# A change to a kernel

A Trainium2 kernel in raw Bass. Each change is traced through the code before it is run; then its result is given, and at the end why.

## The inputs

From the reference program:

~~~python
kernel_name = 'mk_macaron_d1_jaxref_r4_484ca6'
~~~

The reference program's inputs, by name, type and shape:

~~~text
L0_attn_x: float32 [32, 512, 256]
L0_attn_Wq: float32 [256, 256]
L0_attn_Wk: float32 [256, 256]
L0_attn_Wv: float32 [256, 256]
L0_attn_Wf: float32 [256, 256]
L0_attn_g_norm_w: float32 [64]
L0_attn_Wo: float32 [256, 256]
L0_ffn_m1: float32 [256, 64]
L0_ffn_m2: float32 [64, 16, 64]
L0_ffn_mb: float32 [16, 64]
L0_ffn_w1: float32 [256, 16, 64]
L0_ffn_w2: float32 [64, 16, 256]
L0_ffn_b2: float32 [256]
~~~

## The kernel

This version passes the check below. Parts that the changes do not touch are left out, as marked.

~~~python
from contextlib import ExitStack
import concourse.bass as bass
from concourse import mybir
P = 128
BLOCK = 32
class Tile:
    def __init__(self, n0, base, tiles, i=None, unroll=2):
        self.n = n0 if i is None else i * unroll + n0
        self.row = self.n - base
        self.slot = n0 % 2
        self.half = n0 // 2 if i is None else i * (unroll // 2) + n0 // 2
        self.ring = n0 % 4
        self.chunk = (n0 - base) % 4
        self.quarter = n0 // 4 if i is None else i * (unroll // 4) + n0 // 4
        self.seq = (n0 - base) // 4 if i is None else i * (unroll // 4) + (n0 - base) // 4
        self.last = base + tiles
    def has(self, lag):
        return not isinstance(self.n, int) or 0 <= self.n - lag < self.last
def after(eng, sem, tile, lag=0):
    if tile.has(lag):
        eng.wait_ge(sem, tile.n + (1 - lag))
def after_dma(eng, sems, tile, lag=0):
    if tile.has(lag):
        eng.wait_ge(sems[tile.slot], tile.half * 16 + 16 * (1 - lag // 2))
def after_ring_dma(eng, sems, tile, lag=0):
    if tile.has(lag):
        back, ring = divmod(tile.ring - lag, 4)
        eng.wait_ge(sems[ring], tile.quarter * 16 + 16 * (1 + back))
def after_moves(eng, sems, tile, lag=0):
    if tile.has(lag):
        eng.wait_ge(sems[tile.slot], (tile.half * 16 + 16 * (1 - lag // 2)) * (P // BLOCK))
class Phase:
    def __init__(self, stages, tiles, base, unroll, longest_lag, starts_at, opening=None, closing=None):
        self.stages = [(*entry, 0)[:3] for entry in stages]
        self.tiles, self.base, self.unroll, self.starts_at = tiles, base, unroll, starts_at
# ... lines 36 to 62 left out
def build(nc, a, out, tiles, d_model, d_ff, d2, d_low, heads):
    f32, f16, bf16 = mybir.dt.float32, mybir.dt.float16, mybir.dt.bfloat16
    ALU = mybir.AluOpType
    ACT = mybir.ActivationFunctionType
    AX = mybir.AxisListType
    KD = d_model // P
    KF = d_ff // P
    GROUPS = d_ff // d2
    BANK = 512
    EPS = 1e-5
    S_LOW = 64.0
    S_UP = 64.0
    S_DOWN = 16.0
    FFN_SCALE = 0.5 / (S_UP * S_DOWN)
    FLOOR = -3.0e38
    FAR_BELOW = -(2.0 ** 40)
    S_ATT = 64.0
    HD = d_model // heads
    PAIRS = d_model // P
    CHUNKS = 4
    GATE = 1.0 / 8.0
    QK_SCALE = float(HD) ** -0.5
    MIDDLE = P // 2
    ctx = ExitStack()
    with ctx:
        def sb(name, shape, dt=f32):
            return ctx.enter_context(nc.sbuf_tensor(name, shape, dt))
        def sem(name):
            return ctx.enter_context(nc.semaphore(name))
        def pair(name):
            return [sem(f"{name}0"), sem(f"{name}1")]
        def four(name):
            return [sem(f"{name}{r}") for r in range(4)]
        banks = ctx.enter_context(nc.psum_tensor("banks", [P, 8 * BANK], f32))
        def bank(first, count=1):
            return banks[:, first * BANK:(first + count) * BANK]
# ... lines 99 to 140 left out
        MASKS = 5 + P // HD
# ... lines 142 to 160 left out
            def load(self, sp, t, src_t):
                after(sp, self.centred, t, lag=2)
                sp.dma_start(self.x[:, t.slot], src_t[t.row]).then_inc(self.loaded[t.slot], 16)
# ... lines 164 to 171 left out
            def aggregate(self, dve, t):
                if isinstance(t.n, int):
                    after(dve, self.stats_made, t)
                nc.vector.bn_aggr(self.moments[:, t.slot], self.stats_sb[:, t.slot]).then_inc(self.moments_made, 1)
# ... lines 176 to 191 left out
            def turn_blocks(self, dve, t):
                after(dve, self.normed, t)
                after(dve, self.low_made, t, lag=2)
                nc.vector.transpose(self.blocks[:, t.slot], self.xn[:, t.slot]).then_inc(self.blocks_turned, 1)
            def move_blocks(self, sp, t):
                after(sp, self.blocks_turned, t)
                for b in range(P // BLOCK):
                    rows = slice(b * BLOCK, (b + 1) * BLOCK)
                    sp.dma_start(self.xT[:, t.slot, :, rows], self.blocks[rows, t.slot]
                                 ).then_inc(self.moved[t.slot], 16)
            def high(self, act, t, read):
                after_moves(act, self.moved, t)
                after(act, read, t, lag=4)
                nc.scalar.activation(self.xT_hl[:, t.ring, 0], self.xT[:, t.slot], ACT.Copy
                                     ).then_inc(self.high_made, 1)
            def low(self, pool, t):
                after(pool, self.high_made, t)
                nc.gpsimd.tensor_tensor(self.xT_hl[:, t.ring, 1], self.xT[:, t.slot],
                                        self.xT_hl[:, t.ring, 0], ALU.subtract).then_inc(self.low_made, 1)
        norm = Norm("ffn", x_in)
        norm2 = Norm("att", x_out)
        with ExitStack() as staging:
            def st(name, shape, dt=f32):
                return staging.enter_context(nc.sbuf_tensor(name, shape, dt))
# ... lines 216 to 228 left out
            def moved_rows(w):
                return w.rearrange("(q k d) n -> q d k n", k=KD, d=BLOCK)
            def load_low_rank_in(sp):
                for q in range(P // BLOCK):
                    for h in range(2):
                        sp.dma_start(m1_f[q:P:P // BLOCK, :, h * d_low:(h + 1) * d_low], moved_rows(a["m1"])[q]
                                     ).then_inc(loaded["m1"], 16)
# ... lines 236 to 303 left out
            def round_low_rank(act):
                nc.scalar.preload_act_table_set("natural_log_exp_and_others")
                act.wait_ge(loaded["m1"], 32 * P // BLOCK)
                nc.scalar.activation(m1_hl[:, 0], m1_f[:, :, :], ACT.Copy, scale=S_LOW).then_inc(highs_made, 1)
                act.wait_ge(loaded["m2"], 32)
                nc.scalar.activation(m2_high2[:, :], m2_f[:, :], ACT.Copy, scale=S_LOW).then_inc(highs_made, 1)
            def round_up(act):
                act.wait_ge(loaded["w1"], 16 * P // BLOCK)
                nc.scalar.activation(w1_hl[:, 0], w1_f[:, :, :], ACT.Copy, scale=S_UP).then_inc(highs_made, 1)
            def round_down(act):
                act.wait_ge(loaded["w2"], 32)
                nc.scalar.activation(w2_hl[:, 0], w2_f[:, :, :], ACT.Copy, scale=S_DOWN).then_inc(highs_made, 1)
                act.wait_ge(loaded["b2"], 16)
                nc.scalar.activation(half_b2[:, :], b2_f[:, :], ACT.Copy, scale=0.5).then_inc(highs_made, 1)
            def round_attention(act):
                act.wait_ge(loaded["wqkfv"], 64 * P // BLOCK)
                nc.scalar.activation(wqkfv_hl[:, 0], wqkfv_f[:, :, :, :].rearrange("p k n d -> p k (n d)"),
                                     ACT.Copy, scale=S_ATT).then_inc(highs_made, 1)
                act.wait_ge(wo_scaled, 1)
                nc.scalar.activation(wo_hl[:, 0], wo_f[:, :, :], ACT.Copy, scale=S_ATT).then_inc(highs_made, 1)
            def set_ffn_consts(dve):
                nc.vector.memset(step[:, :, :], 0.0).then_inc(consts_set, 1)
                nc.vector.memset(m2_low_mb[d_low:P, :], 0.0).then_inc(consts_set, 1)
                nc.vector.memset(low_h1[d_low:P, :, :], S_LOW).then_inc(consts_set, 1)
            def rest_of_low_rank_in(dve):
                dve.wait_ge(highs_made, 1)
                nc.vector.scalar_tensor_tensor(m1_hl[:, 1], m1_f[:, :, :], S_LOW, m1_hl[:, 0],
                                               ALU.mult, ALU.subtract).then_inc(lows_made, 1)
            def first_parts_of_bias(dve):
                dve.wait_ge(loaded["mb"], 16)
                nc.vector.tensor_scalar(mb_parts[:, 0], mb_f[:, :], S_LOW, None, ALU.mult).then_inc(mb_chain, 1)
                dve.wait_ge(mb_chain, 1)
                nc.vector.scalar_tensor_tensor(mb_rest[:, 0], mb_f[:, :], S_LOW, mb_parts[:, 0],
                                               ALU.mult, ALU.subtract).then_inc(mb_chain, 1)
# ... lines 338 to 348 left out
            def rest_of_up(dve):
                dve.wait_ge(highs_made, 3)
                nc.vector.scalar_tensor_tensor(w1_hl[:, 1], w1_f[:, :, :], S_UP, w1_hl[:, 0],
                                               ALU.mult, ALU.subtract).then_inc(lows_made, 1)
            def rest_of_down(dve):
                dve.wait_ge(highs_made, 4)
                nc.vector.scalar_tensor_tensor(w2_hl[:, 1], w2_f[:, :, :], S_DOWN, w2_hl[:, 0],
                                               ALU.mult, ALU.subtract).then_inc(lows_made, 1)
            def scale_out_weights(dve):
                dve.wait_ge(loaded["wo"], 16 * P // BLOCK)
                dve.wait_ge(loaded["g"], 16 * KD * P // BLOCK)
                nc.vector.tensor_tensor(wo_f[:, :, :], wo_f[:, :, :], g_f[:, :, :].broadcast_to([P, KD, d_model]),
                                        ALU.mult).then_inc(wo_scaled, 1)
# ... lines 362 to 369 left out
        def three(dst, left, right, blocks):
            last = None
            for k in range(blocks):
                for lp, rp in ((0, 0), (0, 1), (1, 0)):
                    last = nc.tensor.matmul(dst, left(lp, k), right(rp, k), start=(k == 0 and lp == rp),
                                            stop=(k == blocks - 1 and lp == 1))
            return last
        def first_only(prepare, eng):
            def stage(t):
                if isinstance(t.n, int) and t.n == 0:
                    prepare(eng)
            return stage
        def ffn_phase(src, dst, base, starts_at, low_ps, res_ps, projected=None):
            src_t = src.rearrange("(t p) d -> t p d", p=P)
            dst_t = dst.rearrange("(t p) d -> t p d", p=P)
            UNROLL, LONGEST_LAG = (4 if projected is not None else 8), 4
            D = d_model
            PER_BANK = BANK // P
# ... lines 388 to 390 left out
            def is_first(t):
                return isinstance(t.n, int) and t.row == 0
            def on_sync(sp):
                def load_residual(t):
                    after(sp, out_made, t, lag=2)
                    sp.dma_start(x_res[:, t.slot], src_t[t.row]).then_inc(res_loaded[t.slot], 16)
                def store(t):
                    after(sp, out_made, t)
                    sp.dma_start(dst_t[t.row], x_out[:, t.slot]).then_inc(out_stored[t.slot], 16)
                def store_projected(t):
                    after(sp, vf_scaled, t)
                    after(sp, swish_made, t)
                    sp.dma_start(projected[t.row], qkvf_out[:, t.slot, 0:3]).then_inc(qkvf_stored[t.slot], 16)
                def store_gates(t):
                    after(sp, S["gate_low"], t)
                    sp.dma_start(gates_by_tile[t.row], gates_out[:, t.ring]).then_inc(gates_stored[t.ring], 16)
                def begin():
                    if in_first:
                        load_low_rank_in(sp)
                    else:
                        for s in range(2):
                            sp.wait_ge(att_stored[s], 16 * 16)
# ... lines 413 to 432 left out
                def add_bias(t):
                    if is_first(t):
                        pool.wait_ge(highs_made, 5)
                    after_dma(pool, res_loaded, t)
                    nc.gpsimd.tensor_tensor(x_res[:, t.slot], x_res[:, t.slot], half_b2[:, :],
                                            ALU.add).then_inc(res_biased, 1)
                stages = [(add_bias, -1), (lambda t: norm.low(pool, t), 3), (lambda t: norm.centre(pool, t), 5)]
                def gate_low(t):
                    after(pool, S["gate_high"], t)
                    high_low = halves_of(gates_out[:, t.ring])
                    nc.gpsimd.tensor_tensor(high_low[:, 1], logsig[:, t.slot], high_low[:, 0], ALU.subtract
                                            ).then_inc(S["gate_low"], 1)
# ... lines 445 to 451 left out
                def mid_high(t):
                    after(act, mid_picked, t)
                    after(act, res_done, t, lag=2)
                    nc.scalar.activation(midT_hl[:, t.slot, 0], mid_ps[t.slot], ACT.Relu
                                         ).then_inc(mid_high_made, 1)
                def low_high(t):
                    after(act, low_done, t)
                    after(act, logits_done, t, lag=2)
                    nc.scalar.activation(low_hl[:, t.slot], low_ps, ACT.Copy).then_inc(low_high_made, 1)
                    nc.scalar.activation(low_h1[0:d_low, t.slot], low_ps[0:d_low, :],
                                         ACT.Copy).then_inc(low_h1_made, 1)
                def swish(t):
                    nc.scalar.preload_act_table_set("silu_and_others")
                    after(act, qk_projected, t)
                    nc.scalar.activation(qkvf_out[:, t.slot, 0:2], qkvf_ps[:, :].rearrange("p (n d) -> p n d", n=2),
                                         ACT.Silu, scale=1.0 / S_ATT).then_inc(swish_made, 1)
                    nc.scalar.preload_act_table_set("natural_log_exp_and_others")
# ... lines 469 to 479 left out
                def gate_high(t):
                    after(act, S["gate_logsig"], t)
                    after_ring_dma(act, gates_stored, t, lag=4)
                    nc.scalar.activation(gates_out[:, t.ring, 1], logsig[:, t.slot], ACT.Exp, scale=GATE)
                    nc.scalar.activation(halves_of(gates_out[:, t.ring])[:, 0], logsig[:, t.slot], ACT.Copy
                                         ).then_inc(S["gate_high"], 1)
                def scale_vf(t):
                    after(act, vf_projected, t)
                    after_dma(act, qkvf_stored, t, lag=2)
                    after(act, S["gate_logsig"], t, lag=2)
                    nc.scalar.activation(qkvf_out[:, t.slot, 2:4], qkvf_ps[:, :].rearrange("p (n d) -> p n d", n=2),
                                         ACT.Copy, scale=1.0 / S_ATT).then_inc(vf_scaled, 1)
                high = (lambda t: norm.high(act, t, mid_picked), 3)
                if in_first:
                    stages = [high, (first_only(round_up, act), 3), (lambda t: norm2.high(act, t, qk_projected), -4),
                              (mid_high, 0), (scale_vf, -5), (low_high, 2), (first_only(round_down, act), 2),
                              (swish, -5), (gate_softplus, -5), (gate_high, -6),
                              (first_only(round_attention, act), -1)]
                    return Phase(stages, tiles, base, UNROLL, LONGEST_LAG, starts_at,
                                 lambda: round_low_rank(act))
                return Phase([(low_high, 2), high, (mid_high, 0)], tiles, base, UNROLL, LONGEST_LAG, starts_at)
            def on_vector(dve):
                groups = runmax[:, :].rearrange("p (g d) -> p g d", g=GROUPS)
                def first_max(t):
                    if is_first(t) and in_first:
                        dve.wait_ge(ident_made, 2)
                        dve.wait_ge(consts_set, 3)
                    after(dve, logits_done, t)
                    nc.vector.tensor_tensor_scan(runmax[:, :], restart[:, :], logits_ps[:, :], FLOOR,
                                                 ALU.add, ALU.max).then_inc(runmax_made, 1)
                def reached(t):
                    after(dve, runmax_made, t)
                    nc.vector.tensor_tensor(step[:, :, 1:d2 + 1], groups,
                                            groups[:, :, d2 - 1:d2].broadcast_to([P, GROUPS, d2]),
                                            ALU.is_equal).then_inc(step_made, 1)
                def reject(t):
                    after(dve, step_made, t)
                    after(dve, mid_picked, t, lag=2)
                    nc.vector.tensor_tensor(
                        unpicked[:, t.slot].rearrange("p (g d) -> p g d", g=GROUPS),
                        step[:, :, 0:d2], step[:, :, 1:d2 + 1],
                        ALU.is_ge).then_inc(unpicked_made, 1)
                def mid_low(t):
                    after(dve, mid_high_made, t)
                    nc.vector.scalar_tensor_tensor(midT_hl[:, t.slot, 1], mid_ps[t.slot], 0.0,
                                                   midT_hl[:, t.slot, 0], ALU.max,
                                                   ALU.subtract).then_inc(mid_low_made, 1)
                def low_low(t):
                    after(dve, low_high_made, t)
                    nc.vector.tensor_tensor(low_hl[d_low:P, t.slot], low_ps[d_low:P, :],
                                            low_hl[d_low:P, t.slot], ALU.subtract).then_inc(low_low_made, 1)
                def finish(t):
                    after(dve, res_done, t)
                    after(dve, res_biased, t)
                    after_dma(dve, out_stored, t, lag=2)
                    if in_first:
                        after(dve, norm2.centred, t, lag=2)
                    nc.vector.scalar_tensor_tensor(x_out[:, t.slot],
                                                   res_ps, FFN_SCALE,
                                                   x_res[:, t.slot], ALU.mult, ALU.add).then_inc(out_made, 1)
                def blocks_of_x1(t):
                    after(dve, norm.stats_made, t, lag=-8)
                    after(dve, norm2.stats_made, t, lag=-1)
                    norm2.turn_blocks(dve, t)
                def gate_logsig(t):
                    after(dve, S["gate_ln"], t)
                    after(dve, S["gate_low"], t, lag=2)
                    nc.vector.scalar_tensor_tensor(logsig[:, t.slot], qkvf_out[:, t.slot, 3], 0.0, lnone[:, t.slot],
                                                   ALU.min, ALU.subtract).then_inc(S["gate_logsig"], 1)
                if in_first:
                    stages = [(finish, -2), (gate_logsig, -6), (lambda t: norm.stats(dve, t), 5),
                              (lambda t: norm2.stats(dve, t, out_made), -2), (blocks_of_x1, -3),
                              (lambda t: norm.aggregate(dve, t), 5), (lambda t: norm2.aggregate(dve, t), -2),
                              (first_only(rest_of_low_rank_in, dve), 5), (first_only(first_parts_of_bias, dve), 5),
                              (lambda t: norm.turn_blocks(dve, t), 4), (first_only(rest_of_low_rank_out, dve), 4),
                              (first_only(rest_of_up, dve), 3), (mid_low, 0), (low_low, 2), (first_max, 1),
                              (reached, 1), (reject, 1), (first_only(rest_of_down, dve), 1),
                              (first_only(scale_out_weights, dve), 0), (first_only(rest_of_attention, dve), -2)]
                    return Phase(stages, tiles, base, UNROLL, LONGEST_LAG, starts_at,
                                 lambda: set_ffn_consts(dve))
                stages = [(finish, -2), (lambda t: norm.stats(dve, t), 5), (low_low, 2), (first_max, 1),
                          (reached, 1), (lambda t: norm.aggregate(dve, t), 5),
                          (lambda t: norm.turn_blocks(dve, t), 4), (reject, 1), (mid_low, 0)]
                return Phase(stages, tiles, base, UNROLL, LONGEST_LAG, starts_at)
            def on_tensor(pe):
                def mask_logits(t):
                    if is_first(t) and in_first:
                        pe.wait_ge(highs_made, 2)
                        pe.wait_ge(lows_made, 2)
                        pe.wait_ge(mb_rows_placed, 16)
                        pe.wait_ge(consts_set, 3)
                    elif is_first(t):
                        pe.wait_ge(S["T_made"], tiles)
                        pe.wait_ge(S["state_sum_made"], tiles // CHUNKS * (CHUNKS - 1))
                    after(pe, low_low_made, t)
                    after(pe, low_h1_made, t)
                    after(pe, runmax_made, t, lag=1)
                    for c in range(2):
                        cols = slice(c * BANK, (c + 1) * BANK)
                        nc.tensor.matmul(logits_ps[:, cols], low_hl[:, t.slot], m2_high2[:, cols],
                                         start=True, stop=False)
                        last = nc.tensor.matmul(logits_ps[:, cols], low_h1[:, t.slot], m2_low_mb[:, cols],
                                                start=False, stop=True)
                    last.then_inc(logits_done, 1)
                def up(t):
                    if is_first(t) and in_first:
                        pe.wait_ge(highs_made, 3)
                        pe.wait_ge(lows_made, 3)
                    elif is_first(t):
                        pe.wait_ge(S["AB_masked"], tiles + 2)
                    elif isinstance(t.n, int) and t.row == 1 and not in_first:
                        pe.wait_ge(S["logit_made"], tiles)
                        pe.wait_ge(S["decay_col_made"], tiles // CHUNKS * (CHUNKS - 1))
                        pe.wait_ge(S["PtT_made"], tiles)
                    after(pe, mid_low_made, t, lag=2)
                    for c in range(KF):
                        cols = slice(c * P, (c + 1) * P)
                        for k in range(KD):
                            for wp, xp in ((0, 0), (0, 1), (1, 0)):
                                nc.tensor.matmul(mid_ps[t.slot][:, cols], w1_hl[:, wp, k, cols],
                                                 xT_hl[:, t.ring, xp, k],
                                                 start=(c % PER_BANK == 0 and k == 0 and wp == xp),
                                                 stop=False, skip_group_check=True)
                def pick(t):
                    if is_first(t) and in_first:
                        pe.wait_ge(ident_made, 1)
                    after(pe, unpicked_made, t)
                    for c in range(KF):
                        cols = slice(c * P, (c + 1) * P)
                        last = nc.tensor.matmul(mid_ps[t.slot][:, cols], unpicked[:, t.slot, cols],
                                                far_ident[:, :], start=False, stop=True,
                                                skip_group_check=True)
                    last.then_inc(mid_picked, 1)
                def low_rank(t):
                    if is_first(t) and in_first:
                        pe.wait_ge(highs_made, 1)
                        pe.wait_ge(lows_made, 1)
                    elif is_first(t):
                        pe.wait_ge(S["expG_made"], tiles)
                        pe.wait_ge(S["decay_rows_made"], tiles // CHUNKS * (CHUNKS - 1))
                    after(pe, norm.low_made, t)
                    after(pe, low_low_made, t, lag=1)
                    after(pe, low_h1_made, t, lag=1)
                    if in_first:
                        after(pe, out_made, t, lag=4)
                    three(low_ps, lambda p, k: m1_hl[:, p, k], lambda p, k: xT_hl[:, t.ring, p, k],
                          KD).then_inc(low_done, 1)
                def down(t):
                    if is_first(t) and in_first:
                        pe.wait_ge(highs_made, 4)
                        pe.wait_ge(lows_made, 4)
                    elif is_first(t):
                        pe.wait_ge(S["o_raw_made"], tiles)
                        pe.wait_ge(S["att_res_added"], tiles)
                    after(pe, mid_low_made, t)
                    after(pe, out_made, t, lag=1)
                    if in_first:
                        after(pe, low_h1_made, t, lag=-3)
                        after(pe, low_low_made, t, lag=-3)
                    three(res_ps,
                          lambda p, k: midT_hl[:, t.slot, p, k], lambda p, k: w2_hl[:, p, k],
                          KF).then_inc(res_done, 1)
                def project_qk(t):
                    after(pe, vf_scaled, t)
                    x1T = norm2.xT_hl
                    for a in range(PAIRS):
                        cols = slice(a * P, (a + 1) * P)
                        three(qkvf_ps[:, cols], lambda p, k: wqkfv_hl[:, p, k, cols],
                              lambda p, k: x1T[:, t.ring, p, k], KD)
                    three(qkvf_ps[:, D:2 * D], lambda p, k: x1T[:, t.ring, p, k],
                          lambda p, k: wqkfv_hl[:, p, k, D:2 * D], KD).then_inc(qk_projected, 1)
                def project_vf(t):
                    if is_first(t):
                        pe.wait_ge(highs_made, 6)
                        pe.wait_ge(lows_made, 5)
                    after(pe, norm2.low_made, t)
                    after(pe, swish_made, t, lag=1)
                    three(qkvf_ps[:, :], lambda p, k: norm2.xT_hl[:, t.ring, p, k],
                          lambda p, k: wqkfv_hl[:, p, k, 2 * D:4 * D], KD).then_inc(vf_projected, 1)
                if in_first:
                    stages = [(up, 0), (pick, 0), (project_vf, -5), (low_rank, 2), (mask_logits, 1),
                              (project_qk, -5), (down, -1)]
                else:
                    stages = [(mask_logits, 1), (low_rank, 2), (up, 0), (pick, 0), (down, -1)]
                return Phase(stages, tiles, base, UNROLL, LONGEST_LAG, starts_at)
            return on_sync, on_gpsimd, on_scalar, on_vector, on_tensor
        def attention_phase(src, projected, dst, starts_at):
            src_t = src.rearrange("(t p) d -> t p d", p=P)
            dst_t = dst.rearrange("(t p) d -> t p d", p=P)
            base, UNROLL, LONGEST_LAG = 0, 4, 6
            D = d_model
            fb = sb
            bank_G, bank_T, bank_state, bank_pair = bank(0), bank(1), bank(2), bank(3, 2)
            bank_logits, bank_PtT, bank_o = bank(5), bank(6), bank(7)
            L_ps, col_ps = bank_logits[:, 0:D], bank_logits[:, D:D + PAIRS]
            o_ps, out_ps = bank_o[:, 0:D], bank_o[:, D:2 * D]
            PtT_ps = bank_PtT[:, 0:D]
            G_ps, decay_ps = bank_G[:, 0:D], bank_G[:, D:2 * D]
            pair_ps = bank_pair[:, :].rearrange("p (z b c) -> p z b c", z=2, b=2)
            qkv = fb("qkv", [P, 4, 3, D])
            gates = fb("gates", [P, 4, 2, D])
            mixed = fb("mixed", [P, 4, 1, D])
            expG = fb("expG", [P, 4, D])
            expnG = fb("expnG", [P, 2, D])
            decay_rows = fb("decay_rows", [P, 4, D])
            decay_own = fb("decay_own", [P, 4, D])
            decay_col = fb("decay_col", [P, 4, PAIRS])
            St = fb("St", [P, 4, D])
            kT_StT = fb("kT_StT", [P, 4, 2, PAIRS, P])
            PtT = fb("PtT", [P, 2, PAIRS, P])
            masked = fb("masked", [P, 2, 2, 2, PAIRS * P])
            logit = fb("logit", [P, 2, D])
            minus_top = fb("minus_top", [P, 2, heads])
            prob = fb("prob", [P, 2, D])
            total = fb("total", [P, 2, heads])
            inv_total = fb("inv_total", [P, 2, heads])
            Pt = fb("Pt", [P, 2, D])
            state = fb("state", [P, 2, 2, PAIRS, P])
            state_sum = fb("state_sum", [P, 2, PAIRS, P])
            o_raw = fb("o_raw", [P, 2, D])
            o_sq = fb("o_sq", [P, 2, D])
            o_sum = fb("o_sum", [P, 2, heads])
            o_sum_eps = fb("o_sum_eps", [P, 2, heads])
            o_rms = fb("o_rms", [P, 2, heads])
            o_norm = fb("o_norm", [P, 2, D])
            o_blocks = fb("o_blocks", [P, 2, D])
            oT_32 = fb("oT_32", [P, 2, KD, P])
            oT = fb("oT", [P, 2, 2, KD, P], f16)
            o_moved = pair("o_moved")
            gates_loaded, mixed_loaded, qkv_loaded = four("gates_loaded"), four("mixed_loaded"), four("qkv_loaded")
            mixed_rows = gates_d[MIDDLE:tiles * P - MIDDLE].rearrange("(t p) n d -> t p n d", p=P)
            res_loaded, x_res, x_out = pair("att_res_loaded"), att_x_res, att_x_out
            def heads_of(ap):
                return ap.rearrange("p (h m) -> p h m", h=heads)
            def pairs_of(ap):
                return ap.rearrange("p (a c) -> p a c", a=PAIRS)
            def per_head(ap):
                return ap.rearrange("p (h a) -> p h a", a=1).broadcast_to([P, heads, HD])
            LATER = range(1, CHUNKS)
            EARLIER = range(0, CHUNKS - 1)
            def after_chunk(eng, sem, t, counted, lag=0):
                chunk = (t.chunk - lag) % CHUNKS
                if chunk in counted and t.has(lag):
                    seq = t.seq + (t.chunk - lag) // CHUNKS
                    eng.wait_ge(sem, seq * len(counted) + chunk - counted[0] + 1)
            def after_last_chunk(eng, sem, t, counted, lag):
                if (t.chunk - lag) % CHUNKS not in counted:
                    lag += 1
                after_chunk(eng, sem, t, counted, lag)
            def on_sync(sp):
                def load_gates(t):
                    after(sp, S["St_made"], t, lag=4)
                    sp.dma_start(gates[:, t.ring], gates_by_tile[t.row]).then_inc(gates_loaded[t.ring], 16)
                def load_mixed(t):
                    if t.chunk:
                        after_chunk(sp, S["decay_col_done"], t, LATER, lag=4)
                        sp.dma_start(mixed[:, t.ring], mixed_rows[t.row - 1, :, 0:1]
                                     ).then_inc(mixed_loaded[t.ring], 16)
                def load_qkv(t):
                    after(sp, S["o_done"], t, lag=4)
                    sp.dma_start(qkv[:, t.ring], projected[t.row]).then_inc(qkv_loaded[t.ring], 16)
                def load_residual(t):
                    after(sp, S["att_res_added"], t, lag=2)
                    sp.dma_start(x_res[:, t.slot], src_t[t.row]).then_inc(res_loaded[t.slot], 16)
                def store(t):
                    after(sp, S["att_res_added"], t)
                    sp.dma_start(dst_t[t.row], x_out[:, t.slot]).then_inc(att_stored[t.slot], 16)
                def move_o(t):
                    after(sp, S["o_turned"], t)
                    for b in range(P // BLOCK):
                        rows = slice(b * BLOCK, (b + 1) * BLOCK)
                        sp.dma_start(oT_32[:, t.slot, :, rows], o_blocks[rows, t.slot]).then_inc(o_moved[t.slot], 16)
                def begin():
                    for r in range(4):
                        sp.wait_ge(gates_stored[r], 16 * 8)
                    for s in range(2):
                        sp.wait_ge(qkvf_stored[s], 16 * 16)
                        sp.wait_ge(out_stored[s], 16 * 16)
                def finish_stores():
                    for s in range(2):
                        sp.wait_ge(att_stored[s], 16 * tiles // 2)
                return Phase([(load_residual, -4), (load_qkv, 2), (load_gates, 4), (load_mixed, 4), (store, -5),
                              (move_o, -3)],
                             tiles, base, UNROLL, LONGEST_LAG, starts_at, begin, finish_stores)
            def on_gpsimd(pool):
                def is_first(t):
                    return isinstance(t.n, int) and t.n == 0
                def own_decay(t):
                    if t.chunk:
                        after_chunk(pool, S["decay_rows_made"], t, LATER)
                        after_chunk(pool, S["Hk_made"], t, LATER, lag=4)
                        nc.gpsimd.tensor_tensor(
                            pairs_of(decay_own[:, t.ring]), pairs_of(decay_rows[:, t.ring]),
                            own_head[:, :].rearrange("p (a c) -> p a c", a=1).broadcast_to([P, PAIRS, P]),
                            ALU.mult).then_inc(S["decay_own_made"], 1)
                def weight(t):
                    after(pool, S["prob_made"], t)
                    after(pool, S["PtT_done"], t, lag=2)
                    nc.gpsimd.tensor_tensor(Pt[:, t.slot], prob[:, t.slot], expG[:, t.ring],
                                            ALU.mult).then_inc(S["Pt_made"], 1)
                def rms(t):
# ... lines 781 to 792 left out
                def o_low(t):
                    after(pool, S["o_high_made"], t)
                    nc.gpsimd.tensor_tensor(oT[:, t.slot, 1], oT_32[:, t.slot], oT[:, t.slot, 0], ALU.subtract
                                            ).then_inc(S["o_low_made"], 1)
                return Phase([(rms, -2), (weight, 0), (own_decay, 2), (o_low, -4)],
                             tiles, base, UNROLL, LONGEST_LAG, starts_at)
            def on_scalar(act):
# ... lines 800 to 814 left out
                def evacuate_T(t):
                    after(act, S["T_done"], t)
                    after(act, S["B_done"], t, lag=4)
                    nc.scalar.activation(kT_StT[:, t.ring],
                                         bank_T[:, :].rearrange("p (n a t) -> p n a t", n=2, a=PAIRS),
                                         ACT.Copy).then_inc(S["T_made"], 1)
# ... lines 821 to 830 left out
                def evacuate_PtT(t):
                    after(act, S["PtT_done"], t)
                    after(act, S["o_done"], t, lag=2)
                    nc.scalar.activation(PtT[:, t.slot], pairs_of(PtT_ps), ACT.Copy).then_inc(S["PtT_made"], 1)
                def square(t):
                    after(act, S["o_raw_made"], t)
                    after(act, S["o_sum_made"], t, lag=2)
                    nc.scalar.activation(o_sq[:, t.slot], o_raw[:, t.slot], ACT.Square
                                         ).then_inc(S["o_sq_made"], 1)
                def o_high(t):
                    after_moves(act, o_moved, t)
                    after(act, S["proj_done"], t, lag=2)
                    nc.scalar.activation(oT[:, t.slot, 0], oT_32[:, t.slot], ACT.Copy
                                         ).then_inc(S["o_high_made"], 1)
# ... lines 845 to 847 left out
            def on_vector(dve):
                def make_St(t):
                    after(dve, S["expnG_made"], t)
                    after_ring_dma(dve, gates_loaded, t)
                    after(dve, S["o_done"], t, lag=4)
                    nc.vector.scalar_tensor_tensor(St[:, t.ring], gates[:, t.ring, 1], 1.0, expnG[:, t.slot],
                                                   ALU.subtract, ALU.mult, reverse0=True
                                                   ).then_inc(S["St_made"], 1)
# ... lines 856 to 881 left out
                def invert_totals(t):
                    after(dve, S["prob_made"], t)
                    nc.vector.reciprocal(inv_total[:, t.slot], total[:, t.slot]
                                         ).then_inc(S["inv_total_made"], 1)
# ... lines 886 to 895 left out
                    else:
                        nc.vector.tensor_copy(state_sum[:, :, :, :], update).then_inc(S["state_sum_made"], 1)
                def decay_Hk(t):
                    if t.chunk:
                        after_chunk(dve, S["decay_own_made"], t, LATER)
                        after_chunk(dve, S["state_sum_made"], t, EARLIER, lag=1)
                        after(dve, S["L_done"], t, lag=2)
                        nc.vector.tensor_tensor(state[:, t.slot, 0], state_sum[:, 0],
                                                pairs_of(decay_own[:, t.ring]), ALU.mult
                                                ).then_inc(S["Hk_made"], 1)
                def decay_Hv(t):
                    if t.chunk:
                        after_chunk(dve, S["decay_col_made"], t, LATER)
                        after_chunk(dve, S["state_sum_made"], t, EARLIER, lag=1)
                        after(dve, S["o_done"], t, lag=2)
                        for a in range(PAIRS):
                            last = nc.vector.scalar_tensor_tensor(
                                state[:, t.slot, 1, a], state_sum[:, 1, a], decay_col[:, t.ring, a:a + 1],
                                own_head[:, :], ALU.mult, ALU.mult)
                        last.then_inc(S["Hv_made"], 1)
                def divide_o(t):
                    after(dve, S["o_done"], t)
                    after(dve, S["inv_total_made"], t)
                    after(dve, S["o_norm_made"], t, lag=2)
                    nc.vector.tensor_tensor(heads_of(o_raw[:, t.slot]), heads_of(o_ps),
                                            per_head(inv_total[:, t.slot]), ALU.mult
                                            ).then_inc(S["o_raw_made"], 1)
                def sum_squares(t):
                    after(dve, S["o_sq_made"], t)
                    nc.vector.tensor_reduce(o_sum[:, t.slot], heads_of(o_sq[:, t.slot]), AX.X, ALU.add
                                            ).then_inc(S["o_sum_made"], 1)
                def turn_o(t):
                    after(dve, S["o_norm_made"], t)
                    after(dve, S["o_low_made"], t, lag=2)
                    nc.vector.transpose(o_blocks[:, t.slot], o_norm[:, t.slot]).then_inc(S["o_turned"], 1)
                def finish(t):
                    after(dve, S["proj_done"], t)
                    after_dma(dve, res_loaded, t)
                    after_dma(dve, att_stored, t, lag=2)
                    nc.vector.scalar_tensor_tensor(x_out[:, t.slot], out_ps, HD ** 0.5 / S_ATT,
                                                   x_res[:, t.slot], ALU.mult, ALU.add
                                                   ).then_inc(S["att_res_added"], 1)
                return Phase([(divide_o, -2), (decay_Hv, 0), (sum_squares, -2), (scale_logits, 0),
                               (mask_AB, 1, 2), (finish, -5), (add_states, 0), (decay_Hk, 1), (turn_o, -3),
                               (invert_totals, 0), (make_St, 2)],
                             tiles, base, UNROLL, LONGEST_LAG, starts_at)
            def on_tensor(pe):
                def is_first(t):
                    return isinstance(t.n, int) and t.n == 0
                def transpose_kSt(t):
                    if is_first(t):
                        pe.wait_ge(runmax_made, tiles)
                    after_ring_dma(pe, qkv_loaded, t)
                    after(pe, S["St_made"], t)
                    after(pe, S["T_made"], t, lag=1)
                    for n, rows in enumerate((qkv[:, t.ring, 1], St[:, t.ring])):
                        for a in range(PAIRS):
                            at = (n * PAIRS + a) * P
                            last = nc.tensor.transpose(bank_T[:, at:at + P], rows[:, a * P:(a + 1) * P],
                                                       ident32[:, :])
                    last.then_inc(S["T_done"], 1)
                def head_products(which, left, right, done):
                    for z in range(2):
                        rows = slice(z * HD, (z + 1) * HD)
                        for a in range(PAIRS):
                            last = nc.tensor.matmul(pair_ps[:, z, which, a * P:(a + 1) * P],
                                                    left(rows, a), right(rows, a), start=True, stop=True)
                    last.then_inc(done, 1)
                def products_A(t):
                    if is_first(t):
                        pe.wait_ge(mid_low_made, tiles)
                    after(pe, S["T_made"], t)
                    after(pe, S["AB_masked"], t, lag=1)
                    qT = pairs_of(qkv[:, t.ring, 0])
                    head_products(0, lambda r, a: kT_StT[r, t.ring, 0, a], lambda r, a: qT[r, a], S["A_done"])
                def products_B(t):
                    after(pe, S["PtT_made"], t)
                    pe.wait_ge(S["AB_masked"], t.n + 2)
                    head_products(1, lambda r, a: kT_StT[r, t.ring, 1, a], lambda r, a: PtT[r, t.slot, a],
                                  S["B_done"])
                def with_state(t, dst, left, which, made, inner, right, done):
                    after_chunk(pe, made, t, LATER)
                    for a in range(PAIRS):
                        if t.chunk:
                            nc.tensor.matmul(dst[:, a * P:(a + 1) * P], left[:, a],
                                             state[:, t.slot, which, a], start=True, stop=True)
                        for z in range(2):
                            at = a * P + z * HD
                            last = nc.tensor.matmul(dst[:, at:at + HD], inner[:, z, a * P:(a + 1) * P],
                                                    right[:, at:at + HD], start=(t.chunk == 0),
                                                    stop=True,
                                                    skip_group_check=True)
                    last.then_inc(done, 1)
                def logits(t):
                    after(pe, S["AB_masked"], t)
                    after_last_chunk(pe, S["decay_col_made"], t, LATER, lag=-1)
                    after(pe, S["logit_made"], t, lag=1)
                    with_state(t, L_ps, pairs_of(qkv[:, t.ring, 0]), 0, S["Hk_made"], masked[:, t.slot, :, 0],
                               St[:, t.ring], S["L_done"])
                def read_out(t):
                    if is_first(t):
                        pe.wait_ge(swish_made, tiles)
                    pe.wait_ge(S["AB_masked"], t.n + 3)
                    after(pe, S["o_raw_made"], t, lag=1)
                    after(pe, S["att_res_added"], t, lag=4)
                    with_state(t, o_ps, PtT[:, t.slot], 1, S["Hv_made"], masked[:, t.slot, :, 1],
                               qkv[:, t.ring, 2], S["o_done"])
                def update_states(t):
                    if t.chunk < CHUNKS - 1:
                        after_last_chunk(pe, S["state_sum_made"], t, EARLIER, lag=1)
                        k, v = qkv[:, t.ring, 1], qkv[:, t.ring, 2]
                        for n, (left, right) in enumerate(((k, St[:, t.ring]), (St[:, t.ring], v))):
                            for a in range(PAIRS):
                                cols = slice(a * P, (a + 1) * P)
                                at = (n * PAIRS + a) * P
                                last = nc.tensor.matmul(bank_state[:, at:at + P], left[:, cols], right[:, cols],
                                                        start=True, stop=True)
                        last.then_inc(S["update_done"], 1)
                def log_gate_sums(t):
                    if is_first(t):
                        pe.wait_ge(masks_made, MASKS)
                        pe.wait_ge(out_made, tiles)
                    after_ring_dma(pe, gates_loaded, t)
                    after(pe, S["expG_made"], t, lag=1)
                    after_last_chunk(pe, S["decay_rows_made"], t, LATER, lag=1)
                    now = halves_of(gates[:, t.ring])
                    for part in range(2):
                        last = nc.tensor.matmul(G_ps, ramp16[:, :], now[:, part],
                                                start=(part == 0), stop=(part == 1))
                    if t.chunk:
                        after_ring_dma(pe, mixed_loaded, t)
                        between = halves_of(mixed[:, t.ring])
                        for part in range(2):
                            last = nc.tensor.matmul(decay_ps, ones16[:, :], between[:, part],
                                                    start=(part == 0), stop=(part == 1))
                    last.then_inc(S["G_done"], 1)
                    if t.chunk:
                        after(pe, S["logit_made"], t, lag=2)
                        after_last_chunk(pe, S["decay_col_made"], t, LATER, lag=1)
                        for a in range(PAIRS):
                            for part in range(2):
                                last = nc.tensor.matmul(col_ps[:, a:a + 1],
                                                        between[:, part, a * P:(a + 1) * P], ones16[:, 0:1],
                                                        start=(part == 0), stop=(part == 1))
                        last.then_inc(S["decay_col_done"], 1)
                def project_out(t):
                    if is_first(t):
                        pe.wait_ge(highs_made, 7)
                        pe.wait_ge(lows_made, 6)
                    after(pe, S["o_low_made"], t)
                    after(pe, S["o_raw_made"], t, lag=-3)
                    after(pe, S["att_res_added"], t, lag=1)
                    three(out_ps, lambda p, k: oT[:, t.slot, p, k], lambda p, k: wo_hl[:, p, k],
                          KD).then_inc(S["proj_done"], 1)
                def transpose_Pt(t):
                    after(pe, S["Pt_made"], t)
                    after(pe, S["PtT_made"], t, lag=1)
                    for a in range(PAIRS):
                        last = nc.tensor.transpose(PtT_ps[:, a * P:(a + 1) * P], Pt[:, t.slot, a * P:(a + 1) * P],
                                                   ident32[:, :])
                    last.then_inc(S["PtT_done"], 1)
                return Phase([(transpose_kSt, 1), (logits, 0), (products_A, 1),
                              (products_B, -1), (project_out, -5), (update_states, 0), (log_gate_sums, 2),
                              (read_out, -1), (transpose_Pt, 0)],
                             tiles, base, UNROLL, LONGEST_LAG, starts_at)
            return on_sync, on_gpsimd, on_scalar, on_vector, on_tensor
        res_loaded, out_stored, att_stored = pair("res_loaded"), pair("out_stored"), pair("att_stored")
        qk_projected, vf_projected = sem("qk_projected"), sem("vf_projected")
        swish_made, vf_scaled = sem("swish_made"), sem("vf_scaled")
        qkvf_stored, qkvf_ps = pair("qkvf_stored"), bank(7)
        gates_stored = four("gates_stored")
        def halves_of(gates):
            return gates[:, 0].bitcast(f16).rearrange("p (n d) -> p n d", n=2)
        S = {n: sem(n) for n in (
            "gate_abs", "gate_exp", "gate_ln", "gate_logsig", "gate_high", "gate_low",
            "G_done", "expG_made", "expnG_made", "decay_rows_made", "decay_own_made",
            "decay_col_done", "decay_col_made", "St_made", "T_done", "T_made",
            "A_done", "B_done", "AB_masked", "L_done", "logit_made", "minus_top_made", "prob_made",
            "inv_total_made", "Pt_made", "PtT_done", "PtT_made",
            "update_done", "state_sum_made", "Hk_made", "Hv_made",
            "o_done", "o_raw_made", "o_sq_made", "o_sum_made", "o_sum_eps_made", "o_rms_made",
            "o_norm_made", "o_turned", "o_high_made", "o_low_made",
            "proj_done", "att_res_added")}
        low_done, low_high_made = sem("low_done"), sem("low_high_made")
        low_h1_made, low_low_made = sem("low_h1_made"), sem("low_low_made")
        logits_done, runmax_made, step_made = sem("logits_done"), sem("runmax_made"), sem("step_made")
        unpicked_made, mid_picked = sem("unpicked_made"), sem("mid_picked")
        mid_high_made, mid_low_made = sem("mid_high_made"), sem("mid_low_made")
        res_done, res_biased, out_made = sem("res_done"), sem("res_biased"), sem("out_made")
        x1 = nc.dram_tensor("x1", [tiles * P, d_model], f32, kind="Internal").ap()
        x2 = nc.dram_tensor("x2", [tiles * P, d_model], f32, kind="Internal").ap()
        projected = nc.dram_tensor("projected", [tiles, P, 3, d_model], f32, kind="Internal").ap()
        gates_d = nc.dram_tensor("gates_d", [tiles * P, 2, d_model], f32, kind="Internal").ap()
        gates_by_tile = gates_d.rearrange("(t p) n d -> t p n d", p=P)
        ATTENTION_AT = tiles + 3
        SECOND_AT = ATTENTION_AT + tiles + 3
        sync_1, gpsimd_1, scalar_1, vector_1, tensor_1 = ffn_phase(
            a["x"], x1, 0, 0, bank(0)[:, d_model:d_model + P], bank(0)[:, 0:d_model], projected)
        sync_2, gpsimd_2, scalar_2, vector_2, tensor_2 = attention_phase(x1, projected, x2, ATTENTION_AT)
        sync_3, gpsimd_3, scalar_3, vector_3, tensor_3 = ffn_phase(
            x2, out, tiles, SECOND_AT, bank(0)[:, 0:P], bank(7)[:, 0:d_model])
        with nc.Block() as block:
            @block.sync
            def _(sp):
                flow(sp, sync_1(sp), sync_2(sp), sync_3(sp))
            @block.gpsimd
            def _(pool):
                flow(pool, gpsimd_1(pool), gpsimd_2(pool), gpsimd_3(pool))
            @block.scalar
            def _(act):
                flow(act, scalar_1(act), scalar_2(act), scalar_3(act))
            @block.vector
            def _(dve):
                flow(dve, vector_1(dve), vector_2(dve), vector_3(dve))
            @block.tensor
            def _(pe):
                flow(pe, tensor_1(pe), tensor_2(pe), tensor_3(pe))
INPUTS = {
    "x": "L0_attn_x", "Wq": "L0_attn_Wq", "Wk": "L0_attn_Wk", "Wv": "L0_attn_Wv", "Wf": "L0_attn_Wf",
    "g": "L0_attn_g_norm_w", "Wo": "L0_attn_Wo", "m1": "L0_ffn_m1", "m2": "L0_ffn_m2", "mb": "L0_ffn_mb",
    "w1": "L0_ffn_w1", "w2": "L0_ffn_w2", "b2": "L0_ffn_b2",
}
def kernel(**inputs):
    import numpy as _np
    import concourse.bacc as _bacc
    from concourse import mybir as _mybir
    from concourse.bass_utils import run_bass_kernel_spmd as _run
    nc = _bacc.Bacc("TRN2", target_bir_lowering=False, num_devices=1)
    arrays, a = {}, {}
    for short, name in INPUTS.items():
        arr = _np.ascontiguousarray(inputs[name])
        if short == "x":
            shape = arr.shape
            arr = arr.reshape(-1, shape[-1])
        arrays[f"in_{name}"] = arr
        a[short] = nc.dram_tensor(f"in_{name}", arr.shape, _mybir.dt.from_np(arr.dtype), kind="ExternalInput").ap()
    tokens, d_model = arrays["in_L0_attn_x"].shape
    d_low, groups, d2 = arrays["in_L0_ffn_m2"].shape
    heads = d_model // arrays["in_L0_attn_g_norm_w"].shape[0]
    out = nc.dram_tensor("out", (tokens, d_model), _mybir.dt.float32, kind="ExternalOutput").ap()
    build(nc, a, out, tokens // P, d_model, groups * d2, d2, d_low, heads)
    r = _run(nc, [arrays], core_ids=[0])
    return r.results[0]["out"].reshape(shape)
~~~

## The check

Each version is built for the chip and then run in the instruction-level simulator with its race detector on. The run must end, and the outputs must be finite and agree with the reference within bounds. A version can fail by a data race, a semaphore race, a deadlock, NaN or inf, wrong values, a read of memory that it has not written, or a refusal by the build. The simulator fills memory that was never written with NaN and refuses most reads of bytes that still belong to an earlier tile.

## Change 1, to the kernel above

~~~diff
--- before.py
+++ after.py
@@ -672,8 +672,8 @@
             bank_G, bank_T, bank_state, bank_pair = bank(0), bank(1), bank(2), bank(3, 2)
             bank_logits, bank_PtT, bank_o = bank(5), bank(6), bank(7)
             L_ps, col_ps = bank_logits[:, 0:D], bank_logits[:, D:D + PAIRS]
-            o_ps, out_ps = bank_o[:, 0:D], bank_o[:, D:2 * D]
-            PtT_ps = bank_PtT[:, 0:D]
+            o_ps = bank_o[:, 0:D]
+            PtT_ps, out_ps = bank_PtT[:, 0:D], bank_PtT[:, D:2 * D]
             G_ps, decay_ps = bank_G[:, 0:D], bank_G[:, D:2 * D]
             pair_ps = bank_pair[:, :].rearrange("p (z b c) -> p z b c", z=2, b=2)
             qkv = fb("qkv", [P, 4, 3, D])
@@ -997,7 +997,6 @@
                         pe.wait_ge(swish_made, tiles)
                     pe.wait_ge(S["AB_masked"], t.n + 3)
                     after(pe, S["o_raw_made"], t, lag=1)
-                    after(pe, S["att_res_added"], t, lag=4)
                     with_state(t, o_ps, PtT[:, t.slot], 1, S["Hv_made"], masked[:, t.slot, :, 1],
                                qkv[:, t.ring, 2], S["o_done"])
                 def update_states(t):
@@ -1043,13 +1042,14 @@
                         pe.wait_ge(highs_made, 7)
                         pe.wait_ge(lows_made, 6)
                     after(pe, S["o_low_made"], t)
-                    after(pe, S["o_raw_made"], t, lag=-3)
+                    after(pe, S["PtT_made"], t, lag=-4)
                     after(pe, S["att_res_added"], t, lag=1)
                     three(out_ps, lambda p, k: oT[:, t.slot, p, k], lambda p, k: wo_hl[:, p, k],
                           KD).then_inc(S["proj_done"], 1)
                 def transpose_Pt(t):
                     after(pe, S["Pt_made"], t)
                     after(pe, S["PtT_made"], t, lag=1)
+                    after(pe, S["att_res_added"], t, lag=5)
                     for a in range(PAIRS):
                         last = nc.tensor.transpose(PtT_ps[:, a * P:(a + 1) * P], Pt[:, t.slot, a * P:(a + 1) * P],
                                                    ident32[:, :])
~~~

### Trace

1. The hunks in order.
 - Hunk 1: `out_ps` moves from `bank_o[:, D:2 * D]` (bank 7) to `bank_PtT[:, D:2 * D]` (bank 6). `o_ps` and `PtT_ps` stay.
 - Hunk 2: `read_out` loses `after(pe, S["att_res_added"], t, lag=4)`.
 - Hunk 3: in `project_out` the wait `o_raw_made, lag=-3` becomes `PtT_made, lag=-4`.
 - Hunk 4: `transpose_Pt` gains `att_res_added, lag=5`.

2. Shape and operand. `qkvf_ps` is one bank of 512 columns viewed as n=2 by D, so D=256. `PtT_ps` is columns 0:256 of bank 6 and `out_ps` is 256:512, disjoint and within 2 KiB. TensorE writes and VectorE reads PSUM as before, and `finish` has one PSUM input, `out_ps`. No space is added.

3. PE order in local step s: transpose_kSt(s+1), logits(s), products_A(s+1), products_B(s-1), project_out(s-5), update_states(s), log_gate_sums(s+2), read_out(s-1), transpose_Pt(s). Bank 6 is now written by project_out and transpose_Pt, read by ACT `evacuate_PtT` and by DVE `finish`.

4. Can project_out write while ACT reads bank 6? Tile n=s-5 waits `PtT_made >= n+5`, which is tile s-1. At s=5, tile 0 waits for 5, the evacuation of tile 4, the latest transpose issued. At s=20, tile 15 waits for 20. At s=tiles, tile tiles-5 waits for `tiles`; for later tiles `has(-4)` is false, but no transpose follows. Closed by `after(pe, S["PtT_made"], t, lag=-4)`.

5. Can transpose_Pt(s) or the ACT read of tile s meet DVE's read of `out_ps`? transpose_Pt(5) waits `att_res_added >= 1`, finish(0); transpose_Pt(20) waits 16, finish(15). ACT reads tile s only after `PtT_done`, so after that finish. Tiles 0 to 4 precede any project_out. Project_out(s-5) against finish(s-6) is held by `att_res_added, lag=1`. In the tail no transposes remain. Every pair of engines on bank 6 is ordered.

6. Accumulation bits: the Trainium skill's PSUM page says `first_mm` clears the whole bank × quadrant. Is a group open when the other starts? `three` finishes its group before transpose_Pt is issued, and matmuls run in program order. A transpose clearing bits hits no open sum, and data in `out_ps` is left alone; it has been read by then anyway. Each later `three` begins with `start`.

7. Deadlock? transpose_Pt(s) needs DVE finish(s-5). Ahead of it in DVE step s stand divide_o(s-2) (o_done from PE step s-1), decay_Hv(s), sum_squares(s-2), scale_logits(s) and mask_AB(s+1). The printed PE producers for these (logits, products_A, products_B) precede project_out in step s. finish needs `proj_done`, issued before transpose_Pt. project_out's PtT_made(s-1) was already required by products_B(s-1). `scale_logits` and `mask_AB` bodies are left out, but read_out(s-1) already needs `AB_masked >= s+2`, and transpose_Pt needs prob, which needs the logits. No cycle appears.

8. Bank 7 after the removals: only read_out writes `o_ps`, with `o_raw_made, lag=1` covering divide_o's read. The removed lag 4 wait guarded `out_ps` there. Buffers keep their own waits: oT by `proj_done` lag 2, x_out by `att_stored` lag 2, `qkv` by `o_done` lag 4. The rolled loop's range is left out in `flow`; the new waits name tiles s-1 and s-5, the tiles already named by products_B and the old read_out wait.

9. Phase boundary: the third phase's `up` for row 1 waits `PtT_made, tiles`, so its slot 1 evidently covers bank 6. It does not wait for `att_res_added`; only `down` does, and up(row 1) is issued before down(row 0). Can up(row 1) overwrite `out_ps` before finish(tiles-1) reads?

10. The chain: sync's opening there runs `sp.wait_ge(att_stored[s], 16 * 16)` for both slots, all 32 tiles' stores. Each `store` waits `att_res_added` of its tile. The third phase's x loads follow, since they read `x2`. Then loaded, normalised, `blocks_turned`, `moved`, `high_made`, `low_made`. PE's low_rank(row 0) waits `norm.low_made >= tiles+1` and precedes up(row 1). So finish(tiles-1) comes before that write by semaphores, whatever order the hidden `flow` interleaves. The question of step 9 closes.

11. At the first boundary, bank 6's first attention writer is still transpose_Pt(0), and its guards are unaltered. project_out comes five steps later.

12. Forecast: no fault found. The riskiest access is up(row 1) of the last phase into bank 6 after `out_ps`, closed only transitively by the `att_stored` wait and `norm.low_made`. Inside attention, the two new waits close bank 6. A pass is expected.

Verdict before the run: it passes the check (chance of passing: 80 in 100).

### Result

The version failed with a data race.

~~~text
PsumBankConflict: PSUM bank conflict (core 0): PE WRITE(banks) and the earlier DVE READ(banks) both use PSUM bank 6, partitions 0-31, and nothing orders them: the earlier instruction is DVE instruction #3244 and engine PE is only synchronized with DVE instructions through #3238.
Prior Instruction I-6499 : DVE TensorScalarPtr wait:S[att_stored1]>=1008 out=[dt.float32@att_x_out_set+256:[[512, 128], [1, 256]]] in=[dt.float32@banks_set+3328:[[4096, 128], [1, 256]], 0.125, dt.float32@att_x_res_set+256:[[512, 128], [1, 256]]] op0=AluOpType.mult reverse0=False op1=AluOpType.add reverse1=False apply_transpose=False is_tensor_scalar_addr=False is_scalar_tensor_tensor=True is_tensor_tensor_scan=False negate_second_output=False  update:S[att_res_added]++1
Current Instruction I-11218 :  PE Matmult out=[dt.float32@banks_set+3072:[[4096, 128], [1, 128]]] in=[dt.float16@ffn_xT_hl_set+512:[[2048, 128], [1, 128]], dt.float16@w1_hl_set+512:[[4096, 128], [1, 128]]] start_tensor_calc=True stop_tensor_calc=False tile_size=(128, 128) tile_position=(0, 0) 
~~~

## Trying a fix

The reader is the attention phase's `finish`: its wait 1008 = 63 * 16 on `att_stored1` is tile 127, and banks+3328 is `out_ps` at bank 6, column 256. The writer at 3072 is the third phase's `up`, row 1: `xT_hl` offset 512 is ring 1, `w1_hl` offset 512 is c=4. Step 10 took tiles as 32. With tile 127, `16 * 16` per slot covers only tiles 0 to 31, so the load chain does not order that `finish`. `up` at row 1 waits for `PtT_made`, covering only the other reader; `down`, the first to wait for all `att_res_added`, is issued later on PE. Hunk 1, which moved `out_ps` to bank 6, set it off. The repair needs the full `att_res_added` count before bank 6's next owner writes, so it belongs in `up`.

~~~diff
--- before.py
+++ after.py
@@ -592,4 +592,5 @@
                         pe.wait_ge(S["decay_col_made"], tiles // CHUNKS * (CHUNKS - 1))
                         pe.wait_ge(S["PtT_made"], tiles)
+                        pe.wait_ge(S["att_res_added"], tiles)
                     after(pe, mid_low_made, t, lag=2)
                     for c in range(KF):
~~~

The new wait puts every attention `finish` before row 1 writes bank 6. `att_res_added` gets exactly one increment per tile, so `tiles` is reachable. The risk is a deadlock through the left-out `flow`, but the message shows the last `finish` running before this matmul, and `up` itself increments nothing, so that `finish` likely depends on nothing behind the wait. Row 0 uses the other slot and keeps its guards. A later hidden fault remains possible but unlikely. Chance of passing: 92 in 100.

The patched version passed the check.

The pass confirms that the missing wait before row 1 was the fault, and the check found no other fault behind it; the patched version was not run on a chip. It cures the fault and keeps the whole change. Columns c=0 to 3 lie in bank 5 and wait too, although they did not need to. The same wait in `down`, later on PE, is now redundant. The forecast's deadlock argument partly guessed at the left-out `flow`.

## Why change 1 failed

The rule is that engines sharing a PSUM bank × quadrant are ordered, whichever columns they touch; it comes from the Trainium skill's PSUM page. Before the change `out_ps` lay in bank 7, whose next-phase writer, `down`, waits `pe.wait_ge(S["att_res_added"], tiles)`. A chip is exposed too (not run there): that page gives `PSUM_COLLISION` and wrong reads for a matmul and a VectorE read that overlap in time.

The trace in hindsight. Step 10 went wrong. It quoted `sp.wait_ge(att_stored[s], 16 * 16)` and called it "all 32 tiles' stores", assuming a tile count that no line gives.

The same semaphores are waited for in `finish_stores` with `16 * tiles // 2`, which scales with `tiles`, while the opening's wait is a fixed number. Two lines of the passing kernel also hinted that phases overlap: `down` waits `S["att_res_added"], tiles`, and `up` waits `S["PtT_made"], tiles`. Both would be idle if the load chain already ordered everything.

Step 9 asked the right question and named the right pair. Its direct answer, that `up` does not wait for `att_res_added`, should have stood until a chain was shown to reach the last tile. Step 12 called this the riskiest access, yet repeated the false closure. The ordering within attention in steps 4 and 5 holds.

To carry over. When a PSUM region moves to another bank, check that the next phase's first access to the new bank by another engine is ordered, by its own wait or through a chain, after the last access to the moved region. Do not let a fixed-count wait stand for "all tiles" unless the printed code ties that number to the tile count.
